# A change to a kernel

A Trainium2 kernel in raw Bass. Each change is traced through the code before it is run; then its result is given, and at the end why.

## The inputs

The reference program's inputs, by name, type and shape:

~~~text
x: float32 [8, 512, 512]
ctx_1024: float32 [8, 77, 512]
L0_xattn_Wq: float32 [512, 512]
L0_xattn_bq: float32 [512]
L0_xattn_Wk: float32 [512, 512]
L0_xattn_bk: float32 [512]
L0_xattn_Wv: float32 [512, 512]
L0_xattn_bv: float32 [512]
L0_xattn_Wo: float32 [512, 512]
L0_xattn_bo: float32 [512]
L0_ffn_ln1_weight: float32 [512]
L0_ffn_ln1_bias: float32 [512]
L0_ffn_ln2_weight: float32 [512]
L0_ffn_ln2_bias: float32 [512]
L0_ffn_qkv_weight: float32 [768, 512]
L0_ffn_proj_weight: float32 [512, 512]
L0_ffn_router_weight: float32 [512, 8]
L0_ffn_moe_w1: float32 [8, 512, 1024]
L0_ffn_moe_w2: float32 [8, 1024, 512]
~~~

## The kernel

This version passes the check below. Parts that the changes do not touch are left out, as marked.

~~~python
from contextlib import ExitStack
import concourse.bass as bass
from concourse import mybir
F32 = mybir.dt.float32
F32R = mybir.dt.float32r
I32 = mybir.dt.int32
F16 = mybir.dt.float16
ALU = mybir.AluOpType
ACT = mybir.ActivationFunctionType
X = mybir.AxisListType.X
P = 128
S = 8
L = 512
D = 512
KT = D // P
H = 16
DH = D // H
SK = 77
NKV = 4
HQ = H // NKV
QKV = D + 2 * NKV * DH
NC = L // P
NT = S * NC
N = S * L
E = 8
F = 1024
FT = F // P
CAP = 1280
BPE = CAP // P
NBLK = E * BPE
GB = 2
GPE = BPE // GB
NG = E * GPE
EPS = 1e-5
SCALE = float(DH) ** -0.5
MASKED = -2.0 ** 100
TB = 32
FX = 7
HUGE = -3e38
ZW = D + E
BATCH = 8
SMALL_WIDTHS = (("bk", KT), ("bq", KT), ("ln1w", KT), ("ln1b", KT), ("ln2w", KT), ("ln2b", KT), ("wr", KT * E),
                ("ident", P), ("mask", SK), ("blocks", 4))
SMALL_PLACES, SMALL = {}, 0
# ... lines 45 to 47 left out
CONST_WIDTHS = (("ranks", E), ("number", NT), ("ramp", P))
CONST_PLACES, CONSTS = {}, 0
# ... lines 50 to 52 left out
CROSS = 27456
class At:
    def __init__(self, c, off, period=8):
        self.c, self.off, self.period = c, off, period
        self.s = off % period
        self.chunk = c + off // period
    def count(self, k, i=0):
        if isinstance(self.c, int):
            return k * (self.period * self.c + self.off) + i
        return self.c * (k * self.period) + (k * self.off + i)
    def turns(self, ring, k=16, i=0):
        return (self.c * (k * (self.period // ring))) + (k * (self.off // ring) + i)
    def within(self, n):
        return not isinstance(self.c, int) or 0 <= self.period * self.c + self.off < n
def need(engine, sem, value):
    if not isinstance(value, int) or value > 0:
        engine.wait_ge(sem, value)
def need_apart(engine, *waits):
    waits = [(sem, v if isinstance(v, int) else engine.to_reg(v)) for sem, v in waits]
    if not all(isinstance(v, int) for _, v in waits):
        engine.wait_ge(waits[0][0], 1)
    for sem, v in waits:
        need(engine, sem, v)
def bc(ap, axis, shape):
    return ap.unsqueeze(axis).to_broadcast(shape)
def build(nc, a, out):
    x2d = a["x"].rearrange("b l d -> (b l) d")
    out2d = out.rearrange("b l d -> (b l) d")
    z2d = nc.dram_tensor("normed_tokens", [N, ZW], F32, kind="Internal").ap()
    mid = nc.dram_tensor("attended_rows", [N, D], F32, kind="Internal").ap()
    whole = ExitStack()
    with whole:
        def sem(name):
            return whole.enter_context(nc.semaphore(name))
        def keeper(stack):
            def sb(name, shape, dt=F32):
                return stack.enter_context(nc.sbuf_tensor(name, shape, dt))
            return sb
# ... lines 91 to 97 left out
        with lasting:
            weights = expert_weights(a, keeper(lasting), sem)
            xg = keeper(lasting)("xg", [P, 2, GB, ZW])
            rows = keeper(lasting)("rows", [P, NBLK], I32)
# ... lines 102 to 109 left out
        with main:
            build_main(nc, a, x2d, mid, out2d, z2d, small, logits, tops, choice, rows, weights, groups, keeper(main), sem)
        experts = ExitStack()
        with experts:
            build_experts(nc, out2d, z2d, small, rows, weights, groups, keeper(experts), sem)
LP = 4
FF = LP + 10
STEPS = NT + FF + 6
EARLY_LOW = FF
KEY_BANKS = (6, 7, 0, 1, 2, 3, 4, 5)
LATE = NT + LP + 2
FIRST_PIECES = {LATE: (0,), LATE + 2: (1,), LATE + 4: (2,), LATE + 6: (3,), LATE + 8: (4,), LATE + 9: (5,),
                LATE + 10: (6,), LATE + 11: (7,)}
CHOICES = ((STEPS - 6, 0, 27), (STEPS - 2, 27, 31), (STEPS, 31, 32))
COUNTS = {STEPS - 5: (0, 7, 1), STEPS - 4: (7, 15, 1), STEPS - 3: (15, 27, 1), STEPS - 1: (27, 31, 2)}
PASSES = ((0, 0), (0, 1), (1, 0))
def tile(i, lag):
    return i - lag if 0 <= i - lag < NT else None
def psum_jobs(i):
    tx, tq, tp, tw = tile(i, 1), tile(i, 2), tile(i, LP), tile(i, LP + 1)
    fz, fq, fs, fo, ft, fr = (tile(i, FF + n) for n in range(6))
    jobs = [("xt", tx, 0, 1)] + [("pt", tp, j, 0) for j in range(4)] + [("p2t", fo, 0, 0), ("zt", fz, 0, 0)]
    if i % 2 == 0:
        jobs += [("q", tq, 0, 0), ("q", tq, 1, 0)]
    jobs += [("wo", tw, 0, 0), ("s2", fs, 0, 1), ("o2", fo, 0, 1), ("s", tq, 0, 0), ("qkv", fq, 0, 1),
             ("lg", fr, 0, 1), ("qkv", fq, 1, 1)]
    if tq is not None and tq < S:
        jobs += [("val", tq, 0, 1)]
    jobs += [("z2t", ft, 0, 1), ("pv", tp, 0, 1), ("pj", fo, 0, 1)]
    return [job for job in jobs if job[1] is not None]
def own_bank(kind, t, j):
    if kind == "q":
        return j
    if kind in ("pt", "val"):
        return 4 + j % 2
    odd = {"xt": t, "pv": t + LP - 1, "wo": t + LP + 1}[kind] % 2
    return 6 + odd
def psum_plan():
    place, ousted, user, turn = {}, {}, [None] * 8, [0, 0]
    def take(job, banks):
        place[job] = banks[0]
        ousted[job] = [user[b] for b in banks if user[b] is not None]
        for b in banks:
            user[b] = job
# ... lines 154 to 168 left out
def build_main(nc, a, x2d, mid, out2d, z2d, small, logits, tops, choice, row_table, weights, groups, sb, sem):
# ... lines 170 to 195 left out
    def part(start, shape):
        size = 1
        for n in shape:
            size *= n
        names = "abcd"[:len(shape)]
        ap = shared_space[:, start:start + size]
        if len(shape) == 1:
            return ap
        return ap.rearrange(f"p ({' '.join(names)}) -> p {' '.join(names)}",
                            **{n: size_n for n, size_n in zip(names, shape)})
# ... lines 206 to 230 left out
    with main_psum:
        ps = main_psum.enter_context(nc.psum_tensor("main_ps", [P, 8, 512], F32))
        small_in, wv_in, wq_in, wo_in, qkv_in, pj_in, bias_in, tok_in = (
            sem(n) for n in ("small_in", "wv_in", "wq_in", "wo_in", "qkv_in", "pj_in", "bias_in", "tok_in"))
        keys_in = [sem(f"keys_in{k}") for k in range(KT)]
        xa_in = [sem(f"xa_in{n}") for n in range(3)]
        xc_in = [sem(f"xc_in{n}") for n in range(2)]
        fx_in = [sem(f"fx_in{n}") for n in range(FX)]
        x2_out = [sem(f"x2_out{n}") for n in range(2)]
        z2_out = [sem(f"z2_out{n}") for n in range(4)]
        base_out = [sem(f"base_out{n}") for n in range(FX)]
        names = ("tok_done key_mm key_done val_mm val_done wq_hi wq_lo wo_hi wo_lo piece_hi piece_lo "
                 "stat_x rstd_x normed_x xt_mm xt_hi xt_lo q_mm q_evac s_mm shifted exp_done rec_done shared pt_mm "
                 "pt_evac pv_mm o_hi o_lo wo_mm bias_x x2_done stat_f rstd_f shift_f z_done zt_mm y_done z_hi z_lo "
                 "qkv_mm q_turned k_turned v_kept v_spread s2_mm s2_sub exp2 rec2_done shared2 p2t_mm p2t_evac "
                 "o2_mm ao_done a_hi a_lo pj_mm h0_done h1_done stat_h rstd_h z2_done base_done z2t_mm y2_done "
                 "lg_mm lg_evac cleared dve_link pool_link "
                 "consts_done counted gap gap_exp weighed prefixed blks hots tabled xg_cleared").split()
        s = {n: sem(n) for n in names}
        const_in = sem("const_in")
        place, ousted = psum_plan()
        read_out = {
            "key": lambda t, j: (s["key_done"], t + 1), "val": lambda t, j: (s["val_done"], t + 1),
            "pt": lambda t, j: (s["pt_evac"], 4 * t + j + 1), "xt": lambda t, j: (s["xt_lo"], t + 1),
            "zt": lambda t, j: (s["y_done"], 4 * t + 4), "o2": lambda t, j: (s["ao_done"], t + 1),
            "q": lambda t, j: (s["q_evac"], 2 * t + 2 * j + 2), "s2": lambda t, j: (s["s2_sub"], t + 1),
# ... lines 257 to 262 left out
        def bank(kind, t, j=0):
            return ps[:, place[kind, t, j], :]
        def bank_free(pe, kind, t, j=0):
            for old, t_old, j_old in ousted[kind, t, j]:
                pe.wait_ge(*read_out[old](t_old, j_old))
        def row0(t):
            return (t % S) * L + (t // S) * P
        def block_rows(dram, f, j):
            first = (f // 8) * P + (f % 8) * 16 + 4 * j
            return dram.rearrange("(s l) d -> s l d", l=L)[:, first:first + 4, :]
        def link(engine, name, counter, instruction):
            counter[0] += 1
            instruction.then_inc(s[name], 1)
            engine.wait_ge(s[name], counter[0])
        def split_matmuls(pe, dst, lhs, rhs):
            for k in range(KT):
                for n, (l, r) in enumerate(PASSES):
                    last = pe.matmul(dst, lhs(l, k), rhs(r, k), start=k == 0 and n == 0,
                                     stop=k == KT - 1 and n == 2)
            return last
        def parts(ap):
            return ap.rearrange("p (k n) -> p k n", k=KT)
        def weight_piece(i):
            n = i - 3
            if not 0 <= n < 8:
                return None
            if n < 4:
                return n, rqkv[:, n, :], [w[:, n, :] for w in wqkv], qkv_in
            return n, rpj[:, n - 4, :], [w[:, n - 4, :] for w in wpj], pj_in
        def chosen(i):
            for n, (at, first_tile, end) in enumerate(CHOICES):
                if at == i:
                    return n, first_tile, end
            return None
        HC = S * SK // 2
        block = main_psum.enter_context(nc.Block())
        @block.sync
        def _(sp):
            def load_x(t):
                need(sp, s["xt_mm"], t - 2)
                sp.dma_start(xa[:, t % 3, :], x2d[row0(t):row0(t) + P, :]).then_inc(xa_in[t % 3], 16)
            for k in range(KT):
# ... lines 305 to 362 left out
        def _(pool):
            linked = [0]
            def power(dst, var, work):
                link(pool, "pool_link", linked, pool.tensor_scalar(work, var, EPS, None, ALU.add))
                return pool.tensor_tensor(dst, work, expo[:, 0:1], ALU.pow)
            def factors(i):
                f = tile(i, FF - 1)
                if f is not None:
                    pool.wait_ge(s["stat_f"], f + 1)
                    var = mvf[:, f % 2, 1:2]
                    pool.tensor_scalar(wf[:, 0:1], var, 1.0 + EPS, EPS * EPS, ALU.mult, ALU.add)
                    link(pool, "pool_link", linked, pool.tensor_scalar(wf[:, 1:2], var, EPS, None, ALU.add))
                    need(pool, s["h0_done"], f - 7)
                    pool.tensor_tensor(rf[:, f % 8, :], wf[:, :], expo[:, :], ALU.pow).then_inc(s["rstd_f"], 1)
                    pool.wait_ge(s["rstd_f"], f + 1)
                    pool.tensor_scalar(shift[:, f % 8:f % 8 + 1], mvf[:, f % 2, 0:1], rf[:, f % 8, 1:2], -1.0,
                                       ALU.mult, ALU.mult).then_inc(s["shift_f"], 1)
# ... lines 380 to 387 left out
            for i in range(STEPS):
# ... lines 389 to 396 left out
                if f is not None:
                    pool.wait_ge(s["stat_h"], f + 1)
                    power(rh[:, f % 2:f % 2 + 1], mvh[:, f % 2, 1:2], wh[:, :]).then_inc(s["rstd_h"], 1)
                    pool.tensor_tensor(fx[:, f % FX, :], fx[:, f % FX, :], h1[:, f % 4, 0:D], ALU.add)\
                        .then_inc(s["base_done"], 1)
                if i > LATE:
# ... lines 403 to 424 left out
                if t is not None:
                    pool.wait_ge(bias_in, 32)
                    pool.wait_ge(xc_in[t % 2], 16 * (t // 2 + 1))
                    pool.tensor_tensor(xc[:, t % 2, :], xc[:, t % 2, :], bo[:, :], ALU.add).then_inc(s["bias_x"], 1)
                t = tile(i, -1)
                if t is not None and t > 1:
# ... lines 431 to 443 left out
                if f is not None:
                    pool.wait_ge(s["gap_exp"], f + 1)
                    later = ex[:, f % 2:f % 2 + 1]
                    link(pool, "pool_link", linked, pool.tensor_scalar(share_sum[:, :], later, 1.0, None, ALU.add))
                    link(pool, "pool_link", linked,
                         pool.tensor_tensor(share[:, 0:1], share_sum[:, :], expo2[:, :], ALU.pow))
# ... lines 450 to 470 left out
        def _(act):
            def norm_x(t):
                act.wait_ge(s["rstd_x"], t + 1)
                act.activation(xa[:, t % 3, :], xa[:, t % 3, :], ACT.Identity, bias=shift_x[:, t % 2:t % 2 + 1],
                               scale=rx[:, t % 2:t % 2 + 1]).then_inc(s["normed_x"], 1)
# ... lines 476 to 479 left out
            def exponentials(i):
                t = tile(i, 2)
                if t is not None:
                    for half in range(2):
                        act.wait_ge(s["shifted"], 2 * t + half + 1)
                        shares = pr[:, t % 2, 2 * half:2 * half + 2, :, :]
                        act.activation(shares, shares, ACT.Exp, scale=SCALE).then_inc(s["exp_done"], 1)
            def high_halves(i):
                t = tile(i, LP)
                if t is not None:
                    act.wait_ge(s["pv_mm"], t + 1)
                    need(act, s["wo_mm"], t)
                    act.activation(oT[0][:, :, :], parts(bank("pv", t)), ACT.Copy).then_inc(s["o_hi"], 1)
# ... lines 493 to 496 left out
            for i in range(STEPS):
                t = tile(i, 1)
                if t is not None:
                    act.wait_ge(s["xt_mm"], t + 1)
                    need(act, s["q_mm"], 2 * (t // 2))
                    act.activation(xT[0][:, :, (t % 2) * P:(t % 2 + 1) * P], parts(bank("xt", t)), ACT.Copy)\
                        .then_inc(s["xt_hi"], 1)
                if i == 2:
                    act.wait_ge(tok_in, 32)
# ... lines 506 to 608 left out
        def _(dve):
            linked = [0]
            def chained(instruction):
                link(dve, "dve_link", linked, instruction)
            def stats(src, bn, mv):
                chained(dve.bn_stats(bn[:, :], src))
                return dve.bn_aggr(mv, bn[:, :])
            def stats_x(t):
                dve.wait_ge(xa_in[t % 3], 16 * (t // 3 + 1))
                need(dve, s["stat_x"], t)
                need(dve, s["rstd_x"], t - 1)
                stats(xa[:, t % 3, :], bnx, mvx[:, t % 2, :]).then_inc(s["stat_x"], 1)
# ... lines 621 to 623 left out
            def choose(n, a, b):
# ... lines 625 to 628 left out
                for k in range(2):
# ... lines 630 to 634 left out
                    if k == 0:
                        chained(dve.scalar_tensor_tensor(rest[:, a:b, :], hot[:, 0, a:b, :], HUGE, src, ALU.mult,
                                                         ALU.add))
                dve.tensor_tensor(choice["both"][:, a:b, :], hot[:, 0, a:b, :], hot[:, 1, a:b, :], ALU.add)\
                   .then_inc(s["counted"], 1)
            def last_tile(t):
                for k in range(2):
                    src = (rest if k else logits)[:, t, :]
                    chained(dve.scalar_tensor_tensor(equal[:, 0, :], src, tops[:, t, k:k + 1], ranks, ALU.is_equal,
                                                     ALU.mult))
                    chained(dve.tensor_reduce(first[:, k, t:t + 1], equal[:, 0, :], X, ALU.max))
                    chained(dve.tensor_scalar(hot[:, k, t, :], ranks, first[:, k, t:t + 1], None, ALU.is_equal))
                    if k == 0:
                        chained(dve.scalar_tensor_tensor(rest[:, t, :], hot[:, 0, t, :], HUGE, src, ALU.mult, ALU.add))
                dve.tensor_tensor(choice["both"][:, t, :], hot[:, 0, t, :], hot[:, 1, t, :], ALU.add)\
                   .then_inc(s["counted"], 1)
            def find_slots():
# ... lines 652 to 654 left out
                places = ps[:, place["place", 0, 0], 0:NT * E].rearrange("p (t e) -> p t e", e=E)
                chained(dve.tensor_scalar(base, first, -float(BPE), float(E * BPE), ALU.mult, ALU.add))
                dve.wait_ge(s["prefixed"], 1)
                chained(dve.tensor_tensor(product, hot, bc(places, 1, [P, 2, NT, E]), ALU.mult))
                chained(dve.tensor_reduce(within, product, X, ALU.add))
                dve.tensor_scalar(over, within, float(CAP), 1000.0, ALU.is_ge, ALU.mult)
                chained(dve.tensor_copy(wi, within))
                chained(dve.tensor_scalar(ri, wi, P - 1, None, ALU.bitwise_and))
                dve.tensor_tensor(base, base, over, ALU.add)
                chained(dve.tensor_copy(row, ri))
                dve.tensor_copy(choice["row16"], ri)
                chained(dve.tensor_tensor(block_start, within, row, ALU.subtract))
                chained(dve.scalar_tensor_tensor(blk, block_start, 1.0 / P, base, ALU.mult, ALU.add))
            def one_hots():
                row, blk, ramps, number = (choice[c] for c in ("row16", "blk", "ramps", "number"))
# ... lines 670 to 682 left out
            def write_rows():
                table = ps[:, place["table", 0, 0], 0:NBLK]
                empty, negative, token = (choice[c] for c in ("empty", "negative", "token"))
                dve.wait_ge(s["tabled"], 2 * NT // BATCH)
                dve.tensor_scalar(negative, table, 0.0, N / 2.0 - 1, ALU.is_lt, ALU.add)
                chained(dve.tensor_scalar(empty, table, 0.0, 2.0 * N - (N / 2.0 - 1), ALU.is_equal, ALU.mult))
                chained(dve.tensor_tensor(token, table, empty, ALU.add))
                chained(dve.tensor_tensor(token, token, negative, ALU.add))
                chained(dve.tensor_copy(row_table[:, :], token))
            for t in range(2):
# ... lines 693 to 696 left out
            def take_keys(first, end):
                for n in range(first, end):
                    m, h = divmod(n, 2)
                    dve.wait_ge(s["key_mm"], n + 1)
                    dve.tensor_scalar(kT[:, m, h * HC:(h + 1) * HC], bank("key", n)[:, 0:HC], bk[:, m:m + 1], None,
                                      ALU.add).then_inc(s["key_done"], 1)
            def low_halves(i):
                t = tile(i, LP + 1)
                if t is not None:
                    dve.wait_ge(s["o_hi"], t + 1)
                    dve.tensor_tensor(oT[1][:, :, :], parts(bank("pv", t)), oT[0][:, :, :].bitcast(F32),
                                      ALU.subtract).then_inc(s["o_lo"], 1)
                t = tile(i, 1)
                if t is not None:
                    dve.wait_ge(s["xt_hi"], t + 1)
                    half = slice((t % 2) * P, (t % 2 + 1) * P)
                    dve.tensor_tensor(xT[1][:, :, half], parts(bank("xt", t)), xT[0][:, :, half].bitcast(F32),
                                      ALU.subtract).then_inc(s["xt_lo"], 1)
            take_keys(0, 6)
            def stats_f(i):
                f = tile(i, FF - 1)
                if f is not None:
                    dve.wait_ge(fx_in[f % FX], 64 * (f // FX + 1))
                    need(dve, s["shift_f"], f - 1)
                    stats(fx[:, f % FX, :], bnf, mvf[:, f % 2, :]).then_inc(s["stat_f"], 1)
            for i in range(STEPS):
# ... lines 723 to 730 left out
                if f is not None:
                    dve.wait_ge(s["h0_done"], f + 1)
                    dve.wait_ge(s["pj_mm"], f + 1)
                    dve.tensor_tensor(h1[:, f % 4, 0:D], bank("pj", f), h1[:, f % 4, 0:D], ALU.add)\
                       .then_inc(s["h1_done"], 1)
                    dve.wait_ge(s["h1_done"], f + 1)
# ... lines 737 to 741 left out
                if t is not None:
# ... lines 743 to 745 left out
                    need(dve, x2_out[t % 2], 16 * (t // 2))
                    dve.tensor_tensor(x2[:, t % 2, :], bank("wo", t), xc[:, t % 2, :], ALU.add)\
                       .then_inc(s["x2_done"], 1)
                if i > LATE:
                    stats_f(i)
                f = tile(i, FF + 2)
                if f is not None:
# ... lines 753 to 755 left out
                    chained(dve.tensor_reduce(nm2[:, :], scores, X, ALU.max, negate=True))
                    dve.tensor_tensor(p2, scores, bc(nm2[:, :], 2, [P, 16, TB]), ALU.add).then_inc(s["s2_sub"], 1)
                f = tile(i, FF + 3)
                if f is not None:
# ... lines 760 to 763 left out
                if t is not None:
# ... lines 765 to 767 left out
                    if t < S:
                        m = mask.unsqueeze(1).unsqueeze(1).to_broadcast([P, 4, 4, SK])
                        chained(dve.tensor_tensor(scores, scores, m, ALU.add))
                    chained(dve.tensor_reduce(nm[:, :].rearrange("p (b g) -> p b g", b=4), scores, X, ALU.max,
                                              negate=True))
# ... lines 773 to 777 left out
                if t is not None:
                    need(dve, s["pt_mm"], 4 * (t - 1))
                    for half in range(2):
                        dve.tensor_tensor(pr[:, t % 2, 2 * half:2 * half + 2, :, :],
                                          scores[:, 2 * half:2 * half + 2, :, :],
                                          bc(nm[:, 8 * half:8 * half + 8].rearrange("p (b g) -> p b g", b=2), 3,
                                             [P, 2, 4, SK]), ALU.add).then_inc(s["shifted"], 1)
                f = tile(i, FF + 4)
                if f is not None:
# ... lines 787 to 791 left out
                if f is not None:
                    dve.wait_ge(s["exp2"], f + 1)
                    need(dve, s["shared2"], f - 1)
                    chained(dve.tensor_reduce(den2[:, :], p2, X, ALU.add))
                    dve.reciprocal(rec2[:, f % 2, :], den2[:, :]).then_inc(s["rec2_done"], 1)
                t = tile(i, 2)
                if t is not None and t < S:
                    dve.wait_ge(s["val_mm"], t + 1)
                    dve.wait_ge(bias_in, 32)
                    dve.tensor_tensor(va[:, t, :, :], bank("val", t)[0:SK, :].rearrange("p (h d) -> p h d", h=H),
                                      bv.rearrange("p (h d) -> p h d", h=H), ALU.add).then_inc(s["val_done"], 1)
                f = tile(i, FF + 1)
                if f is not None:
# ... lines 805 to 828 left out
                if t is not None:
                    need(dve, s["shared"], 2 * (t - 1))
                    for half in range(2):
                        heads = slice(8 * half, 8 * half + 8)
                        dve.wait_ge(s["exp_done"], 2 * t + half + 1)
                        shares = pr[:, t % 2, 2 * half:2 * half + 2, :, :].rearrange("p b g k -> p (b g) k")
                        chained(dve.tensor_reduce(den[:, heads], shares, X, ALU.add))
                        dve.reciprocal(rec[:, t % 2, heads], den[:, heads]).then_inc(s["rec_done"], 1)
                f = tile(i, FF - 1)
# ... lines 838 to 848 left out
        def _(pe):
            def transposes(kind, t, src):
                bank_free(pe, kind, t)
                for k in range(KT):
                    last = pe.transpose(bank(kind, t)[:, k * P:(k + 1) * P], src[:, k * P:(k + 1) * P], ident)
                return last
# ... lines 855 to 877 left out
            for i in range(STEPS):
                tx, tq, tp, tw = tile(i, 1), tile(i, 2), tile(i, LP), tile(i, LP + 1)
                fz, fq, fs, fo, ft, fr = (tile(i, FF + n) for n in range(6))
                if tx is not None:
                    pe.wait_ge(s["normed_x"], tx + 1)
                    transposes("xt", tx, xa[:, tx % 3, :]).then_inc(s["xt_mm"], 1)
                if tp is not None:
                    for b in range(4):
# ... lines 886 to 897 left out
                if i % 2 == 0 and tq is not None:
                    pe.wait_ge(s["xt_lo"], tq + 2)
                    pe.wait_ge(s["wq_lo"], 1)
                    for j in range(2):
# ... lines 902 to 925 left out
                    pe.wait_ge(s["v_spread"], fo + 1)
                    bank_free(pe, "o2", fo)
                    for g in range(NKV):
                        last = pe.matmul(bank("o2", fo)[:, g * P:(g + 1) * P], p2T[:, g, :],
                                         vbd[:, g, :, :].rearrange("p j d -> p (j d)"), start=True, stop=True)
                    last.then_inc(s["o2_mm"], 1)
                if tq is not None:
                    pe.wait_ge(s["q_evac"], 4 * (tq // 2) + 4)
                    pe.wait_ge(s["key_done"], 8)
                    bank_free(pe, "s", tq)
                    for g in range(4):
                        for b in range(4):
                            rows = slice(b * DH, (b + 1) * DH)
                            last = pe.matmul(ps[:, b, g * SK:(g + 1) * SK],
                                             qT[rows, g, (tq % 2) * P:(tq % 2 + 1) * P],
                                             kT[rows, g, (tq % S) * SK:(tq % S + 1) * SK], start=True, stop=True)
                    last.then_inc(s["s_mm"], 1)
                if fq is not None:
                    pe.wait_ge(s["piece_lo"], 8)
                    pe.wait_ge(s["z_lo"], fq + 1)
                    bank_free(pe, "qkv", fq, 0)
                if fr is not None:
                    pe.wait_ge(s["y2_done"], 4 * fr + 4)
                    bank_free(pe, "lg", fr)
                for k in range(KT):
                    if fq is not None:
                        for n, (l, r) in enumerate(PASSES):
                            last = pe.matmul(bank("qkv", fq, 0), zT[fq % 2][l][:, k, :], wqkv[r][:, k, 0:D],
                                             start=k == 0 and n == 0, stop=k == KT - 1 and n == 2)
                        if k == KT - 1:
                            last.then_inc(s["qkv_mm"], 1)
                    if fr is not None:
                        last = pe.matmul(bank("lg", fr)[:, 0:E], y2[:, k, :], wr[:, k, :], start=k == 0,
                                         stop=k == KT - 1)
                        if k == KT - 1:
                            last.then_inc(s["lg_mm"], 1)
                if fq is not None:
                    bank_free(pe, "qkv", fq, 1)
                    split_matmuls(pe, bank("qkv", fq, 1)[:, 0:QKV - D], lambda h, k: zT[fq % 2][h][:, k, :],
                                  lambda h, k: wqkv[h][:, k, D:QKV]).then_inc(s["qkv_mm"], 1)
                if tq is not None and tq < S:
                    pe.wait_ge(wv_in, 16)
                    bank_free(pe, "val", tq)
                    for k in range(KT):
                        last = pe.matmul(bank("val", tq)[0:SK, :], cT[:, k, tq * SK:(tq + 1) * SK], rv[:, k, :],
                                         start=k == 0, stop=k == KT - 1)
                    last.then_inc(s["val_mm"], 1)
                if ft is not None:
                    pe.wait_ge(s["z2_done"], ft + 1)
                    transposes("z2t", ft, h1[:, ft % 4, 0:D]).then_inc(s["z2t_mm"], 1)
                if tp is not None:
                    pe.wait_ge(s["pt_evac"], 4 * tp + 4)
                    need(pe, s["val_done"], min(tp + 1, S))
                    bank_free(pe, "pv", tp)
                    for g in range(4):
                        for b in range(4):
                            last = pe.matmul(bank("pv", tp)[b * DH:(b + 1) * DH, g * P:(g + 1) * P],
                                             va[:, tp % S, 4 * g + b, :], pT[:, b, g, :], start=True, stop=True)
                    last.then_inc(s["pv_mm"], 1)
                if fo is not None:
                    pe.wait_ge(s["a_lo"], fo + 1)
                    bank_free(pe, "pj", fo)
                    split_matmuls(pe, bank("pj", fo), lambda h, k: aT[h][:, k, :], lambda h, k: wpj[h][:, k, :])\
                        .then_inc(s["pj_mm"], 1)
                if i in COUNTS:
                    count_places(*COUNTS[i])
            count_places(NT - 1, NT, len(CHOICES)).then_inc(s["prefixed"], 1)
            for old, t_old, j_old in ousted["table", 0, 0]:
                pe.wait_ge(*read_out[old](t_old, j_old))
            for b in range(2 * NT // BATCH):
                pe.wait_ge(s["hots"], b + 1)
                for n in range(BATCH):
                    last = pe.matmul(ps[:, place["table", 0, 0], 0:NBLK], choice["hot_row"][:, b % 2, :, n],
                                     choice["hot_blk"][:, b % 2, :, n], start=b == 0 and n == 0,
                                     stop=b == 2 * NT // BATCH - 1 and n == BATCH - 1)
                last.then_inc(s["tabled"], 1)
def routing_buffers(sb):
    buffers = {"consts": sb("consts", [P, CONSTS]), "orders": sb("orders", [P, 3 * P], F16),
               "ramps": sb("ramps", [P, P, BATCH], F16), "number": sb("number16", [P, NT], F16),
               "row16": sb("row16", [P, 2, NT], F16), "blk": sb("blk", [P, 2, NT], F16), "both": sb("both", [P, NT, E], F16),
               "hot_row": sb("hot_row", [P, 2, P, BATCH], F16),
               "is_blk": sb("is_blk", [P, 2, NBLK, BATCH], F16), "hot_blk": sb("hot_blk", [P, 2, NBLK, BATCH], F16),
               "equal": sb("equal", [P, NT, E]), "hot": sb("hot", [P, 2, NT, E]), "rest": sb("rest", [P, NT, E]),
               "product": sb("product", [P, 2 * NT * E]), "empty": sb("empty", [P, NBLK]),
               "negative": sb("negative", [P, NBLK]), "token": sb("token", [P, NBLK])}
    for name in ("first", "within", "row", "over", "base", "block_start"):
        buffers[name] = sb(name, [P, 2, NT])
    for name in ("wi", "ri"):
        buffers[name] = sb(name, [P, 2, NT], I32)
    return {name: buffer[tuple(slice(None) for _ in buffer.shape)] for name, buffer in buffers.items()}
CH = 8
PER = 2 * GPE
TURN = (2, 3, 1, 4, 0)
def table_col(g, b):
    e, turn = divmod(g.s, GPE)
    at = At(g.c, g.off - turn + TURN[turn], PER)
    return at.count(GB, b)
def expert_weights(a, sb, sem):
    w1 = [[sb(f"w1_0{h}", [P, KT, F], F32R) for h in range(2)]]
    w2 = [[sb(f"w2_0{h}", [P, FT, D], F32R) for h in range(2)]]
    raw = sb("raw", [P, 2, F])
    raw_in = [sem(f"raw_in{i}") for i in range(2)]
    s = {n: sem("e_" + n) for n in ("w_hi", "w_lo", "fc1_mm", "fc2_mm")}
    def weight_piece(p, half, j):
        if j < 4:
            return w1[p][half][:, j, :]
        return w2[p][half][:, 2 * (j - 4):2 * (j - 4) + 2, :].rearrange("p f n -> p (f n)")
    def weights_free(engine, c, p, j):
        if isinstance(c, int) and c == 0:
            return
        last = At(c, GPE * p - GPE - 1, PER)
        if j < 4:
            engine.wait_ge(s["fc1_mm"], last.count(4, 4))
        else:
            engine.wait_ge(s["fc2_mm"], last.count(GB, GB))
    def load(sp, e, c, p, j):
        n = At(c, CH * p + j, 2 * CH)
        need(sp, s["w_lo"], n.count(1, -1))
        if j < 4:
            sp.dma_start(raw[:, j % 2, :], a["L0_ffn_moe_w1"].rearrange("e (k p) f -> (e k) p f", p=P)
                         [bass.ds(e * KT + j, 1), :, :].rearrange("a p f -> (a p) f"))\
              .then_inc(raw_in[j % 2], 16)
        else:
            src = a["L0_ffn_moe_w2"].rearrange("e (q f p) n -> (e q) p f n", f=2, p=P)
            sp.dma_start(raw[:, j % 2, :].rearrange("p (f n) -> p f n", f=2),
                         src[bass.ds(e * 4 + (j - 4), 1), :, :, :].rearrange("a p f n -> (a p) f n"))\
              .then_inc(raw_in[j % 2], 16)
    def high(act, c, p, j):
        n = At(c, CH * p + j, 2 * CH)
        act.wait_ge(raw_in[j % 2], At(c, (CH * p + j) // 2, CH).count(16, 16))
        weights_free(act, c, p, j)
        act.activation(weight_piece(p, 0, j), raw[:, j % 2, :], ACT.Copy).then_inc(s["w_hi"], 1)
    def low(pool, c, p, j):
        n = At(c, CH * p + j, 2 * CH)
        pool.wait_ge(s["w_hi"], n.count(1, 1))
        weights_free(pool, c, p, j)
        pool.tensor_tensor(weight_piece(p, 1, j), raw[:, j % 2, :],
                           weight_piece(p, 0, j).bitcast(F32), ALU.subtract).then_inc(s["w_lo"], 1)
    return {"w1": w1, "w2": w2, "load": load, "high": high, "low": low, "counts": s}
def build_experts(nc, out2d, z2d, small, rows_table, weights, groups, sb, sem):
    ident, ln2w, ln2b = small["ident"], small["ln2w"], small["ln2b"]
    w1, w2, load, high, low = (weights[n] for n in ("w1", "w2", "load", "high", "low"))
    sb("first_expert", [P, CROSS])
    w1.append([sb(f"w1_1{h}", [P, KT, F], F32R) for h in range(2)])
    w2.append([sb(f"w2_1{h}", [P, FT, D], F32R) for h in range(2)])
    xg, yk, gl, og = (groups[n] for n in ("xg", "yk", "gl", "og"))
    xT = [[sb(f"gT_{p}{h}", [P, KT, GB * P], F32R) for h in range(2)] for p in range(2)]
    hT = [groups["hT"], [sb(f"hT_1{h}", [P, FT, GB * P], F32R) for h in range(2)]]
    idx = sb("idx", [P, PER, GB], I32)
    kept = sb("kept", [P, PER, GB])
    W = GB * P
    with ExitStack() as st:
        pT = st.enter_context(nc.psum_tensor("gather_ps", [P, GB, 512], F32))
        pH = st.enter_context(nc.psum_tensor("hidden_ps", [P, 4, 512], F32))
        pY = st.enter_context(nc.psum_tensor("expert_ps", [P, GB, 512], F32))
        names = ("copied scattered xt_mm share_kept yk_done xt_hi xt_lo gelu h_lo "
                 "summed").split()
        s = {**weights["counts"], **{n: sem("e_" + n) for n in names}}
        gathered = [[sem(f"e_gathered{i}_{k}") for k in range(GB)] for i in range(2)]
        block = st.enter_context(nc.Block())
        def pipeline(engine, step):
            for i in range(PER):
                step(0, i)
            with engine.Fori(1, NG // PER) as c:
                for i in range(PER):
                    step(c, i)
            for i in range(PER):
                step(NG // PER, i)
        def expert_column(g):
            if isinstance(g.chunk, int):
                return slice(D + 2 * g.chunk + g.s // GPE, D + 2 * g.chunk + g.s // GPE + 1)
            return bass.ds(g.chunk * 2 + (D + g.s // GPE), 1)
        @block.sync
        def _(sp):
            for j in range(CH):
                load(sp, 1, 0, 1, j)
            with sp.Fori(1, E // 2) as c:
                for p in range(2):
                    for j in range(CH):
                        load(sp, c * 2 + p, c, p, j)
        def weights_free(engine, c, p, j):
            if isinstance(c, int) and c == 0:
                return
            last = At(c, GPE * p - GPE - 1, PER)
            if j < 4:
                engine.wait_ge(s["fc1_mm"], last.count(4, 4))
            else:
                engine.wait_ge(s["fc2_mm"], last.count(GB, GB))
        def split_pieces(c, i):
            p, g = divmod(i, GPE)
            if isinstance(c, int) and (c == E // 2 or (c == 0 and p == 0)):
                return []
            at = (0, 2, 4, 6, 7, 8)
            return [(c, p, j) for j in range(at[g], at[g + 1])]
        @block.gpsimd
        def _(pool):
            def rows(g, k):
                return bass.IndirectOffsetOnAxis(ap=idx[:, g.s, k:k + 1], axis=0)
            def step(c, i):
                g = At(c, i - 3, PER)
                if g.within(NG):
                    pool.tensor_copy(idx[:, g.s, :], rows_table[:, bass.ds(table_col(g, 0), GB)])\
                        .then_inc(s["copied"], 1)
                    need_apart(pool, (s["copied"], g.count(1, 1)), (s["share_kept"], g.count(1, -1)))
                    for k in range(GB):
                        pool.indirect_dma_start(out=xg[:, g.s % 2, k, :], out_offset=None, in_=z2d[:, :],
                                                in_offset=rows(g, k), bounds_check=N - 1,
                                                oob_is_err=False).then_inc(gathered[g.s % 2][k], 16)
                for piece in split_pieces(c, i):
                    low(pool, *piece)
                g = At(c, i - 7, PER)
                if g.within(NG):
                    need_apart(pool, (s["summed"], g.count(GB, GB)))
                    for k in range(GB):
                        pool.indirect_dma_start(out=out2d[:, :], out_offset=rows(g, k), in_=og[:, k, :],
                                                in_offset=None, bounds_check=N - 1, oob_is_err=False,
                                                compute_op=ALU.add).then_inc(s["scattered"], 16)
            pipeline(pool, step)
            pool.wait_ge(s["scattered"], 32 * NG)
        @block.scalar
        def _(act):
            def step(c, i):
                g = At(c, i - 6, PER)
                if g.within(NG):
                    for q in range(4):
                        act.wait_ge(s["fc1_mm"], g.count(4, q + 1))
                        need(act, s["h_lo"], g.count(4, q - 1))
                        act.activation(gl[:, q % 2, :], pH[:, q, :], ACT.Gelu_apprx_tanh)
                        need(act, s["fc2_mm"], g.count(GB, -GB))
                        act.activation(hT[g.s % 2][0][:, 2 * q:2 * q + 2, :].rearrange("p f n -> p (f n)"), pH[:, q, :],
                                       ACT.Gelu_apprx_tanh).then_inc(s["gelu"], 1)
                g = At(c, i - 4, PER)
                if g.within(NG):
                    for k in range(KT):
                        act.wait_ge(s["yk_done"], g.count(KT, k + 1))
                        need(act, s["fc1_mm"], g.count(4, -4))
                        act.activation(xT[g.s % 2][0][:, k, :], yk[:, k % 2, :], ACT.Copy).then_inc(s["xt_hi"], 1)
                for piece in split_pieces(c, i):
                    high(act, *piece)
            pipeline(act, step)
        @block.vector
        def _(dve):
            def step(c, i):
                g = At(c, i - 6, PER)
                if g.within(NG):
                    par = g.s % 2
                    for q in range(4):
                        dve.wait_ge(s["gelu"], g.count(4, q + 1))
                        need(dve, s["fc2_mm"], g.count(GB, -GB))
                        o = [hT[par][h][:, 2 * q:2 * q + 2, :].rearrange("p f n -> p (f n)") for h in range(2)]
                        dve.tensor_tensor(o[1], gl[:, q % 2, :], o[0].bitcast(F32), ALU.subtract)\
                           .then_inc(s["h_lo"], 1)
                g = At(c, i - 4, PER)
                if g.within(NG):
                    dve.wait_ge(s["xt_mm"], g.count(1, 1))
                    dve.tensor_scalar(kept[:, g.s, :], xg[:, g.s % 2, :, expert_column(g)], 1.0, None, ALU.mult)\
                       .then_inc(s["share_kept"], 1)
                    for k in range(KT + 1):
                        if k < KT:
                            need(dve, s["xt_lo"], g.count(KT, k - 1))
                            dve.tensor_scalar(yk[:, k % 2, :].rearrange("p (b n) -> p b n", b=GB),
                                              pT[:, :, k * P:(k + 1) * P], ln2w[:, k:k + 1], ln2b[:, k:k + 1],
                                              ALU.mult, ALU.add).then_inc(s["yk_done"], 1)
                        if k > 0:
                            dve.wait_ge(s["xt_hi"], g.count(KT, k))
                            dve.tensor_tensor(xT[g.s % 2][1][:, k - 1, :], yk[:, (k - 1) % 2, :],
                                              xT[g.s % 2][0][:, k - 1, :].bitcast(F32), ALU.subtract).then_inc(s["xt_lo"], 1)
                g = At(c, i - 7, PER)
                if g.within(NG):
                    for k in range(GB):
                        dve.wait_ge(s["fc2_mm"], g.count(GB, k + 1))
                        need(dve, s["scattered"], g.count(32))
                        dve.wait_ge(s["share_kept"], g.count(1, 1))
                        dve.tensor_scalar(og[:, k, :], pY[:, k, :], kept[:, g.s, k:k + 1], None, ALU.mult)\
                           .then_inc(s["summed"], 1)
            dve.memset(pH[:, :, :], 0.0)
            dve.memset(pY[:, :, :], 0.0)
            pipeline(dve, step)
        @block.tensor
        def _(pe):
            def first_row(g):
                return pe.value_load(rows_table[0:1, bass.ds(table_col(g, 0), 1)], min_val=0, max_val=2 * N)
            def step(c, i):
                g = At(c, i - 6, PER)
                if g.within(NG):
                    row = first_row(g)
                    p = g.s // GPE
                    if g.s % GPE == 0:
                        pe.wait_ge(s["w_lo"], c * (2 * CH) + (CH * (g.off // GPE) + 4))
                    pe.wait_ge(s["xt_lo"], g.count(KT, KT))
                    with pe.If(row < N):
                        for q in range(4):
                            need(pe, s["gelu"], g.count(4, q - 3))
                            for f in range(2):
                                cols = slice((2 * q + f) * P, (2 * q + f + 1) * P)
                                for k in range(KT):
                                    for n, (l, r) in enumerate(PASSES):
                                        last = pe.matmul(pH[:, q, f * W:(f + 1) * W], w1[p][l][:, k, cols],
                                                         xT[g.s % 2][r][:, k, :], start=k == 0 and n == 0,
                                                         stop=k == KT - 1 and n == 2)
                            last.then_inc(s["fc1_mm"], 1)
                    with pe.Else():
                        need(pe, s["gelu"], g.count(4))
                        pe.sem_inc(s["fc1_mm"], 4)
                g = At(c, i - 4, PER)
                if g.within(NG):
                    need(pe, s["yk_done"], g.count(KT))
                    for k in range(GB):
                        pe.wait_ge(gathered[g.s % 2][k], g.turns(2, 16, 16))
                        for m in range(KT):
                            last = pe.transpose(pT[:, k, m * P:(m + 1) * P], xg[:, g.s % 2, k, m * P:(m + 1) * P],
                                                ident[:, :])
                    last.then_inc(s["xt_mm"], 1)
                g = At(c, i - 7, PER)
                if g.within(NG):
                    row = first_row(g)
                    p = g.s // GPE
                    par = g.s % 2
                    if g.s % GPE == 0:
                        pe.wait_ge(s["w_lo"], c * (2 * CH) + (CH * (g.off // GPE) + CH))
                    pe.wait_ge(s["h_lo"], g.count(4, 4))
                    with pe.If(row < N):
                        for k in range(GB):
                            need(pe, s["summed"], g.count(GB, k - 1))
                            for f in range(FT):
                                for n, (l, r) in enumerate(PASSES):
                                    last = pe.matmul(pY[:, k, :], hT[par][l][:, f, k * P:(k + 1) * P],
                                                     w2[p][r][:, f, :], start=f == 0 and n == 0,
                                                     stop=f == FT - 1 and n == 2)
                            last.then_inc(s["fc2_mm"], 1)
                    with pe.Else():
                        need(pe, s["summed"], g.count(GB))
                        pe.sem_inc(s["fc2_mm"], GB)
            pipeline(pe, step)
NAMES = ["x", "L0_xattn_bv", "L0_xattn_bo", "L0_ffn_moe_w1", "L0_ffn_moe_w2"]
COLUMNS = {"bk": "L0_xattn_bk", "bq": "L0_xattn_bq", "ln1w": "L0_ffn_ln1_weight", "ln1b": "L0_ffn_ln1_bias",
           "ln2w": "L0_ffn_ln2_weight", "ln2b": "L0_ffn_ln2_bias"}
ROWS = {"wq_rows": "L0_xattn_Wq", "wk_rows": "L0_xattn_Wk", "wv_rows": "L0_xattn_Wv", "wo_rows": "L0_xattn_Wo"}
def constants(np):
    f32 = np.float32
    p = np.arange(P)
    seq, pos, block = p % TB // 4, p % 4, p // TB
    allowed = (pos[:TB, None] == pos[None, :TB]) & (seq[None, :TB] <= seq[:TB, None])
    place = block * 4 + pos
    number = seq[:, None] * L + place[:, None] + np.arange(NT)[None, :] * 16 - N // 2
    number = number + (number >= 0)
    return {
        "ident": np.eye(P, dtype=f32),
        "mask": np.where(p[:, None] >= np.arange(SK)[None, :], 0.0, MASKED).astype(f32),
        "blocks": (block[:, None] == np.arange(4)[None, :]).astype(f32),
        "token_sel": np.tile(np.eye(TB, dtype=f32), (1, 4)),
        "token_mask": np.tile(np.where(allowed, 0.0, MASKED).astype(f32), (1, 16)),
        "routing_orders": np.concatenate(
            [((seq[:, None] == seq[None, :]) & (place[:, None] < place[None, :])), seq[:, None] == seq[None, :],
             seq[:, None] < seq[None, :]], axis=1).astype(f32),
        "routing_consts": np.concatenate(
            [np.tile(E - np.arange(E), (P, 1)), number,
             np.tile(np.arange(P), (P, 1))], axis=1).astype(f32),
    }
def kernel(**inputs):
    import numpy as np
    import concourse.bacc as bacc
    from concourse.bass_utils import run_bass_kernel_spmd
    def rows(w):
        return w.reshape(KT, P, -1).transpose(1, 0, 2)
    nc = bacc.Bacc("TRN2", target_bir_lowering=False, num_devices=1)
    laid = {name: inputs[name] for name in NAMES}
    tables = constants(np)
    pieces = {name: np.asarray(inputs[of]).reshape(KT, P).T for name, of in COLUMNS.items()}
    pieces["wr"] = rows(np.asarray(inputs["L0_ffn_router_weight"])).reshape(P, KT * E)
    pieces.update({name: tables.pop(name) for name in ("ident", "mask", "blocks")})
    laid["small"] = np.concatenate([pieces[name] for name, _ in SMALL_WIDTHS], axis=1)
    laid.update({name: rows(np.asarray(inputs[of])) for name, of in ROWS.items()})
    laid["ctx_columns"] = rows(np.asarray(inputs["ctx_1024"]).reshape(S * SK, D).T)
    groups = np.asarray(inputs["L0_ffn_qkv_weight"]).reshape(NKV, HQ + 2, DH, D)
    laid["qkv_rows"] = rows(np.concatenate([groups[:, :HQ].reshape(D, D), groups[:, HQ].reshape(P, D),
                                            groups[:, HQ + 1].reshape(P, D)]).T)
    laid["proj_rows"] = rows(np.asarray(inputs["L0_ffn_proj_weight"]).T)
    laid.update(tables)
    arrays, aps = {}, {}
    for name, v in laid.items():
        v = np.ascontiguousarray(v)
        arrays[name + "_dram"] = v
        aps[name] = nc.dram_tensor(name + "_dram", v.shape, mybir.dt.from_np(v.dtype), kind="ExternalInput").ap()
    out = nc.dram_tensor("out_dram", (S, L, D), F32, kind="ExternalOutput").ap()
    build(nc, aps, out)
    result = run_bass_kernel_spmd(nc, [arrays], core_ids=[0])
    return result.results[0]["out_dram"]
~~~

## The check

Each version is built for the chip and then run in the instruction-level simulator with its race detector on. The run must end, and the outputs must be finite and agree with the reference within bounds. A version can fail by a data race, a semaphore race, a deadlock, NaN or inf, wrong values, a read of memory that it has not written, or a refusal by the build. The simulator fills memory that was never written with NaN and refuses most reads of bytes that still belong to an earlier tile.

## Change 1, to the kernel above

~~~diff
--- before.py
+++ after.py
@@ -1078,9 +1078,10 @@
         pT = st.enter_context(nc.psum_tensor("gather_ps", [P, GB, 512], F32))
         pH = st.enter_context(nc.psum_tensor("hidden_ps", [P, 4, 512], F32))
         pY = st.enter_context(nc.psum_tensor("expert_ps", [P, GB, 512], F32))
-        names = ("copied scattered xt_mm share_kept yk_done xt_hi xt_lo gelu h_lo "
+        names = ("copied xt_mm share_kept yk_done xt_hi xt_lo gelu h_lo "
                  "summed").split()
         s = {**weights["counts"], **{n: sem("e_" + n) for n in names}}
+        scattered = [sem(f"e_scattered{k}") for k in range(GB)]
         gathered = [[sem(f"e_gathered{i}_{k}") for k in range(GB)] for i in range(2)]
         block = st.enter_context(nc.Block())
         def pipeline(engine, step):
@@ -1135,13 +1136,15 @@
                     low(pool, *piece)
                 g = At(c, i - 7, PER)
                 if g.within(NG):
-                    need_apart(pool, (s["summed"], g.count(GB, GB)))
+                    need(pool, scattered[GB - 1], g.count(16))
                     for k in range(GB):
+                        need_apart(pool, (s["summed"], g.count(GB, k + 1)))
                         pool.indirect_dma_start(out=out2d[:, :], out_offset=rows(g, k), in_=og[:, k, :],
                                                 in_offset=None, bounds_check=N - 1, oob_is_err=False,
-                                                compute_op=ALU.add).then_inc(s["scattered"], 16)
+                                                compute_op=ALU.add).then_inc(scattered[k], 16)
             pipeline(pool, step)
-            pool.wait_ge(s["scattered"], 32 * NG)
+            for k in range(GB):
+                pool.wait_ge(scattered[k], 16 * NG)
         @block.scalar
         def _(act):
             def step(c, i):
@@ -1194,7 +1197,7 @@
                 if g.within(NG):
                     for k in range(GB):
                         dve.wait_ge(s["fc2_mm"], g.count(GB, k + 1))
-                        need(dve, s["scattered"], g.count(32))
+                        need(dve, scattered[k], g.count(16))
                         dve.wait_ge(s["share_kept"], g.count(1, 1))
                         dve.tensor_scalar(og[:, k, :], pY[:, k, :], kept[:, g.s, k:k + 1], None, ALU.mult)\
                            .then_inc(s["summed"], 1)
~~~

### Trace

1. The hunks, in order.
   - Names: the single semaphore `scattered` leaves the `s` dictionary. A list `scattered` of GB = 2 semaphores, `e_scattered0` and `e_scattered1`, is added.
   - Pool step: the one wait `summed >= g.count(GB, GB)` becomes a wait on `scattered[1] >= g.count(16)` before the loop and a wait `summed >= g.count(GB, k + 1)` inside it. Scatter k now increments `scattered[k]` by 16.
   - Pool tail: `32 * NG` on one semaphore becomes `16 * NG` on each of two.
   - Vector step: the wait before writing `og[:, k, :]` changes from `scattered >= 32g` to `scattered[k] >= 16g`.
   - No buffer, bank, shape or index changes.

2. Names. `build_experts` is printed in full. The old `s["scattered"]` was used by the pool step, the pool tail and the vector step, and all three are rewritten. The scalar, tensor and sync blocks never name it. `scattered` is bound in the same scope as `gathered`, before the blocks are defined, so the closures find it. The two new semaphore strings clash with no printed string. The semaphore total grows by one. The printed ones come to about 140 (80 names and 30 others in `build_main`, 6 in `expert_weights`, then 4 + 9 + 2 here and the unseen few), against the 256 per core in the Trainium skill's overview page, of which some are reserved.

3. Count arithmetic. GPE = 5, PER = 10, NG = 40. For the scatter, `g = At(c, i - 7, PER)`.
   - First part, c = 0: `within` admits i = 7, 8, 9, which are groups 0, 1, 2. At group 0 `g.count(16)` is 0 and `need` emits nothing; `g.count(2, k + 1)` is 1, then 2.
   - Loop, c = 1, i = 0: off = -7, so `count(16)` = 160 - 112 = 48, which is 16·3, and `count(2, 1)` = 20 - 14 + 1 = 7, which is 2·3 + 1. This is group 3.
   - Loop, c = 2, i = 5: group 18, 320 - 32 = 288 = 16·18, and summed 37 and 38.
   - Last part, c = 4: i = 0..6 gives groups 33..39. Group 39 waits for 624, then 79 and 80.
   - Tail: 40 scatters of 16 on each semaphore give 640 = `16 * NG`. Both tail waits can be met, and each covers every scatter of its k.

4. Does the vector engine still keep off `og[:, k, :]` until the earlier scatter has read it? Group g, k waits `need(dve, scattered[k], g.count(16))`, so scatter k of groups 0 to g-1 must have completed. `og[:, 0, :]` is read only by scatter 0 and `og[:, 1, :]` only by scatter 1. The k = 0 wait no longer covers scatter 1, but that scatter reads the other slice. New overlap: scatter 0 of group g may read `og[:, 0, :]` while the vector engine writes `og[:, 1, :]`; the index k separates them. No byte is shared.

5. Does scatter k read a finished row block? The vector engine increments `summed` on the writing `tensor_scalar` itself, once per k. Group 3: k = 0 raises it to 7 and k = 1 to 8. The pool waits 7 before scatter 0 and 8 before scatter 1. Only that engine increments `summed`, in order, so value 2g + k + 1 means exactly that write is done.

6. Accumulating DMAs into `out2d`. The Trainium skill's DMA page warns that an accumulate reads its destination and writes it later, and that another write landing between is lost, whatever the queue. One token may sit in two experts, so groups of different experts must not overlap in time. Formerly `summed >= 2g + 2` implied `scattered >= 32g`, so both earlier scatters were done.
   - Scatter 0 of group g: the direct wait `scattered[1] >= 16g` covers scatter 1 of g-1. `summed >= 2g + 1` follows the vector engine's own `scattered[0] >= 16g`, which covers scatter 0 of g-1.
   - Scatter 1 of group g: it comes after those waits on the same pool queue.
   Without the added `need(pool, scattered[GB - 1], ...)`, scatter 0 of g could have met scatter 1 of g-1. The added line closes exactly that.

7. Scatters 0 and 1 of one group. They can still be in flight together, as formerly: the wait between them is on `summed`, not on a completion. Can they name one row? BPE = 10 and GB = 2, so a group lies inside one expert, and a token takes a slot once per expert, because the two choices of `choose` differ (`rest` pushes the first choice down by HUGE). Empty slots carry a number beyond N - 1 and are dropped by `bounds_check=N - 1, oob_is_err=False`. The slot construction is partly left out, but the change alters neither the rows nor this pairing. Disjoint rows remain disjoint.

8. Could a wait on `scattered[k]` be met by the wrong increments? The DMA page warns that two DMAs in flight on one semaphore can fill each other's count. Scatter 0 of group g is issued after `summed >= 2g + 1`, hence after `scattered[0] >= 16g`; scatter 1 is issued after a direct wait on `scattered[1] >= 16g`. Each semaphore therefore has at most one DMA in flight. At group 18 `scattered[0]` stands at 288 before the next 16 begin, so 304 is reached only when all shares of that DMA have landed. No clear is involved.

9. Deadlock? For group g the vector engine's k = 0 needs scatter 0 of g-1, which needs `summed` 2g - 1, raised by its own group g-1. Its k = 1 needs scatter 1 of g-1, which needs `summed` 2g, also from group g-1. The pool's new wait needs scatter 1 of g-1, issued in the pool's own previous step. Each of these waits on a scatter points to an earlier group. The tensor engine waits `summed` at `g.count(GB, k - 1)`, or `g.count(GB)` in the `Else`, both earlier groups. In the `Else` path `fc2_mm` is raised by 2 at once and the vector engine still does both k, so `summed` and both semaphores advance for empty groups too. The chain has no cycle.

10. The buffer `idx`. Scatter of group g reads `idx[:, g.s, k]`; the copy for group g + 10 rewrites that slot. In one step the gather's group is four ahead of the scatter's, so the copy for g + 10 follows the pool's issue of scatter g + 5, whose waits have seen both scatters of g complete. For group 0 the overwrite comes after scatter 5, long after `scattered[0]` and `scattered[1]` passed 16.

11. `need_apart` and registers. `need_apart` with one pair turns the value into a register, adds a static wait for 1 on `summed`, then waits on the register. It now runs twice per step, each before one indirect DMA; the static 1 is already satisfied in the loop, since group 0 ran in the first part. The plain `need(pool, scattered[1], expression)` has the same form as `pool.wait_ge(s["w_hi"], n.count(1, 1))` in `low`, on the same engine. One more register value and one more expression per step are legal forms; bacc allocates registers, and each value dies at its wait.

12. Weighing. The semaphore split keeps every slice of `og` guarded and every earlier scatter finished before a later group's accumulate starts. The riskiest new access is scatter 0 of group g against scatter 1 of group g-1 in `out2d`, now that the pool no longer waits for both sums; `need(pool, scattered[GB - 1], g.count(16))` closes it. The forecast is that this version passes, with small doubt left for the builder's handling of the extra register waits.

Verdict before the run: it passes the check (chance of passing: 90 in 100).

### Result

The version passed the check. It also gave the right result on a Trainium2 chip.

## Why change 1 passed

A near version failed with a data race:

~~~text
RaceCondition: Single-core race (core 0)
READ(out_dram) without proper synchronization with prior op WRITE(out_dram) that updates e_scattered1 to 160, but this READ only waited on e_scattered1 >= 144. Both are SDMA packets (numbered per (queue, engine) ring, over the whole run, in the order their producers registered them): prior is packet #47 on SWDGE queue 0 (qPoolDynamic) engine 0; current is packet #50 on SWDGE queue 0 (qPoolDynamic) engine 2: different SDMA engines of one queue, and nothing but a waited semaphore orders packets across engines. Remedy: wait the earlier DMA's semaphore before issuing the later one, or keep every p [cut]
[cut]
~~~

From that version to this one:

~~~diff
--- before.py
+++ after.py
@@ -1137,4 +1137,5 @@
                 g = At(c, i - 7, PER)
                 if g.within(NG):
+                    need(pool, scattered[GB - 1], g.count(16))
                     for k in range(GB):
                         need_apart(pool, (s["summed"], g.count(GB, k + 1)))
~~~

The weakest place is `out2d`, where every scatter is an accumulating DMA. The skill's DMA page gives the rule: an accumulate reads its destination and writes it later, a write landing in between is lost, and the later DMA is to wait for the earlier DMA's completion semaphore.

With per-k waits, scatter 0 of group g waits for `summed` 2g + 1. Through the vector engine's `need(dve, scattered[k], g.count(16))` that implies scatter 0 of group g-1 is done. For scatter 1 it implies completion only through group g-2. The added `need(pool, scattered[GB - 1], g.count(16))` supplies the missing wait.

The near version lacks exactly that line. Its message has a WRITE that takes `e_scattered1` to 160, which is scatter 1 of group 9, and a READ that waited only for 144. The READ is likely scatter 0 of group 10, whose `summed` 21 gives `e_scattered0` 160 but `e_scattered1` only 144. In this version group 10 waits for 160 first.

The two scatters of one group may still overlap. They were allowed to overlap before the change as well, when one `summed` wait preceded both.

The trace in hindsight. The forecast was right. Step 6 decided it: it names scatter 0 of g against scatter 1 of g-1 and the closing line, and the near run shows that race without it. One side count in step 2 is false: "30 others in `build_main`" should be 38: 8 single ones from `small_in` to `tok_in`, 4 + 3 + 2 + 7 + 2 + 4 + 7 in the lists from `keys_in` to `base_out`, and `const_in`. The printed total is then 80 + 38 + 6 + 15 = 139, still below the 256 on the core, of which some are reserved. The other counts recompute, 48, 288, 624 and 640 among them. Step 7 leaned partly on left-out slot construction and step 11 on the builder's register handling; the passing run settles both for this input.

To carry over. When one completion semaphore of accumulating DMAs into a shared DRAM tensor is split per buffer, check that each DMA still waits for every earlier DMA that may touch the same rows, including those now counted on the other semaphore.
